# A change to a kernel

A Trainium2 kernel in raw Bass. Each change is traced through the code before it is run; then its result is given, and at the end why.

## The inputs

From the reference program:

~~~python
kernel_name = 'mk_seq_postln_d2_jaxref_r8_6ba805'
~~~

The reference program's inputs, by name, type and shape:

~~~text
L0_attn_inputs: float32 [16, 256, 128]
L0_attn_ln1_g: float32 [128]
L0_attn_ln1_b: float32 [128]
L0_attn_ln2_g: float32 [128]
L0_attn_ln2_b: float32 [128]
L0_attn_tm_mix_k: float32 [128]
L0_attn_tm_mix_v: float32 [128]
L0_attn_tm_mix_r: float32 [128]
L0_attn_tm_Wk: float32 [128, 128]
L0_attn_tm_Wv: float32 [128, 128]
L0_attn_tm_Wr: float32 [128, 128]
L0_attn_time_decay: float32 [128]
L0_attn_time_first: float32 [128]
L0_attn_Wo: float32 [128, 128]
L0_attn_cm_mix_k: float32 [128]
L0_attn_cm_mix_r: float32 [128]
L0_attn_cm_Wk: float32 [128, 512]
L0_attn_cm_Wv: float32 [512, 128]
L0_attn_cm_Wr: float32 [128, 128]
L0_ffn_router_w: float32 [128, 8]
L0_ffn_router_b: float32 [8]
L0_ffn_w1: float32 [8, 128, 1024]
L0_ffn_b1: float32 [8, 1024]
L0_ffn_w2: float32 [8, 512, 128]
L0_ffn_b2: float32 [8, 128]
L1_attn_W_qkv: float32 [128, 384]
L1_attn_qn_w: float32 [128]
L1_attn_kn_w: float32 [128]
L1_attn_W_out: float32 [128, 128]
L1_attn_b_out: float32 [128]
L1_ffn_gamma_x: float32 [128]
L1_ffn_gamma_slot: float32 [128]
L1_ffn_slot_embeds: float32 [8, 64, 128]
L1_ffn_w1: float32 [128, 512]
L1_ffn_w2: float32 [512, 128]
~~~

## The kernel

This version passes the check below. Parts that the changes do not touch are left out, as marked.

~~~python
from contextlib import ExitStack
import concourse.bass as bass
from concourse import mybir
ALU = mybir.AluOpType
ACT = mybir.ActivationFunctionType
F32 = mybir.dt.float32
BF16 = mybir.dt.bfloat16
I32 = mybir.dt.int32
AX = mybir.AxisListType.X
P = 128
U = 2
C_IDENT, C_UPPER, C_BLOCK, C_HEADS = 0, 128, 256, 384
C_FIRST, C_TILE, C_COUNT, C_RESET, C_DIAG, C_END = 400, 408, 448, 480, 736, 752
(V_G1, V_B1, V_G2, V_B2, V_MK, V_MV, V_MR, V_CK, V_CR, V_DECAY, V_FIRST, V_QN, V_N) = range(13)
R_KN, R_BOUT, R_GX, R_GS, R_N = range(5)
class Chain:
    def __init__(self, eng, sem, turn=0, per_turn=0):
        self.eng, self.sem, self.turn, self.per_turn, self.n = eng, sem, turn, per_turn, 0
    def step(self, ins):
        ins.then_inc(self.sem, 1)
        self.n += 1
        return self.n
    def wait(self, n=None):
        n = self.n if n is None else n
        self.eng.wait_ge(self.sem, self.turn * self.per_turn + n if self.per_turn else n)
    def close(self):
        assert self.n == self.per_turn, f"per_turn should be {self.n}"
# ... lines 28 to 30 left out
def two_layer_kernel(nc, x_in, vecs_in, rows_in, consts_in, w, out):
    SEQ, T, D = x_in.shape
# ... lines 33 to 35 left out
    HID = w["cm_Wk"].shape[1]
    HC = HID // P
    E, _, GLU = w["w1"].shape
    XH = GLU // 2
    XC = XH // P
# ... lines 41 to 54 left out
    with ctx:
# ... lines 56 to 59 left out
        def sem(name, scope=ctx):
# ... lines 61 to 66 left out
        def pair(name, scope=ctx):
            return [sem(f"{name}{u}", scope) for u in range(U)]
        def sb(name, shape, dt=F32, scope=ctx):
            return scope.enter_context(nc.sbuf_tensor(name, shape, dt))
        banks = ctx.enter_context(nc.psum_tensor("banks", [P, 8, 512], F32))
        def bank(u, k, lo=0, hi=512):
            return banks[:, 4 * u + k, lo:hi]
# ... lines 74 to 85 left out
        GC = GLU // P
# ... lines 87 to 90 left out
        ffn_w1 = sb("ffn_w1", [P, HID])
# ... lines 92 to 116 left out
        y_stored = pair("expert_rows_stored")
        layer0 = ExitStack()
# ... lines 119 to 126 stand in the diff
        decay = sb("decay", [P, 3], scope=layer0)
        NEG_W, U_PLUS_W, MINUS_U_W = decay[:, 0:1], decay[:, 1:2], decay[:, 2:3]
        exp_decay = sb("exp_decay", [P, 1], scope=layer0)
# ... lines 130 to 136 left out
        cm_w_sem = sem("channel_weights_loaded", rwkv_sems)
        tm_mixed = sem("time_weights_mixed", rwkv_sems)
        cm_mixed = sem("channel_weights_mixed", rwkv_sems)
        rw = ExitStack()
        def bufs(name, shape, dt=F32, scope=rw):
            return [sb(f"{name}{u}", shape, dt, scope) for u in range(U)]
# ... lines 143 to 151 left out
        normed1 = bufs("normed1", [P, NT, D])
        normed2 = bufs("normed2", [P, NT, D])
# ... lines 154 to 159 stand in the diff
        below_peak = bufs("below_peak", [P, 4, T])
        take = bufs("take", [P, 2, 2, T])
# ... lines 162 to 178 left out
        R = {n: pair(n, rwkv_sems) for n in """x_in_loaded x_res_loaded
            var1 var2 var3 rstd1 rstd2 rstd3 normed1_ready normed2_ready normed3_ready
            turned1 turned2 h1_ready h2_ready kv_ready r_ready r_done delta_ready args_ready exps_ready y_ready
            wo_ready x1_ready x01_ready kc_ready relu_ready sq_ready rc_ready rc_done cv_ready
            turned3 xa_cols_ready logits_ready take_ready xa_saved""".split()}
# ... lines 184 to 226 left out
        borders_set = sem("borders_set", rwkv_sems)
# ... lines 228 to 230 left out
        pool_rwkv = {k: sem(f"pool_rwkv{k}", rwkv_sems) for k in (1, 2, 3)}
# ... lines 232 to 236 left out
        def follows(turn):
            return not isinstance(turn, int) or turn > 0
# ... lines 239 to 250 left out
        def bufs(name, shape, dt=F32, scope=ex):
            return [sb(f"{name}{u}", shape, dt, scope) for u in range(U)]
# ... lines 253 to 293 left out
            def step(parts, s, h):
                for u in range(U):
                    if "S" in parts and u < pairs_of(parts, "S"):
                        sp.wait_ge(y_rows_ready[u], s + 2)
                        sp.dma_start(sorted_y[bass.ds((s * U + u) * P, P), :], y_rows[u][:, :]
                                     ).then_inc(y_stored[u], 16)
                    if "W" in parts and not (isinstance(s, int) and (s + 3) * U + u >= USED_TILES):
                        settle(sp, lin_ready[u], s + 2, sp_passed)
                        load_w1(s + 3, (h + 1) % 2, u)
# ... lines 303 to 319 left out
        def experts_tensor(pe):
            def expert_of(turn, u):
                return pe.value_load(tile_expert[0:1, bass.ds(turn * U + u, 1)], min_val=0, max_val=E - 1)
            def step(parts, i, h):
                s = i * 2 + h
                for u in range(U):
                    if "S" in parts and u < pairs_of(parts, "S"):
                        e2 = expert_of(s, u)
                        pe.wait_ge(hidden_ready[u], s + 1)
                        pe.wait_ge(y_rows_ready[u], s + 1)
                        dst = bank(u, 3, 0, D)
                        for c in range(XC):
                            last = pe.matmul(dst, hidden[u][:, c, :], w2[:, bass.ds(e2, 1), c, :].squeeze(1),
                                             start=(c == 0), stop=(c == XC - 1))
                        last.then_inc(down_ready[u], 1)
                    if "F" in parts and u < pairs_of(parts, "F"):
                        parity = (h + 1) % 2
                        pe.wait_ge(w1_loaded[parity][u], (i + (h + 1) // 2) * 16 + 16)
                        pe.wait_ge(xg_cols_ready[u], s + 2)
                        for k, first, done in ((2, XC, gate_in_ready), (1, 0, lin_ready)):
                            for c in range(XC):
                                lo = (first + c) * P
                                last = pe.matmul(bank(u, k, c * P, (c + 1) * P),
                                                 w1[parity][u][:, lo:lo + P], xg_cols[u][:, :],
                                                 start=True, stop=True)
                            last.then_inc(done[u], 1)
                    if u == 0 and "T" in parts:
                        for v in range(U):
                            pe.wait_ge(xg_loaded[h][v], i * 16 + 32)
                            if "F" in parts:
                                pe.wait_ge(xg_cols_ready[v], s + 2)
                            pe.transpose(bank(v, 0, 0, P), xg[h][v][:, :], ident).then_inc(xg_turned[v], 1)
# ... lines 352 to 358 left out
        def experts_scalar(act):
            def step(parts, i, h):
                s = i * 2 + h
                for u in range(U):
                    if "F" in parts and u < pairs_of(parts, "F"):
                        e1 = act.value_load(tile_expert[0:1, bass.ds((s + 1) * U + u, 1)], min_val=0, max_val=E - 1)
                        act.wait_ge(gate_in_ready[u], s + 2)
                        for c in range(XC):
                            act.activation(gate[u][:, c, :], bank(u, 2, c * P, (c + 1) * P), ACT.Sigmoid,
                                           bias=b1_cols[:, bass.ds(e1 * GC + XC + c, 1)]
                                           ).then_inc(gate_ready[u], 1)
                    if "T" in parts:
                        act.wait_ge(xg_turned[u], s + 3)
                        if "F" in parts:
                            act.wait_ge(lin_ready[u], s + 2)
                        act.activation(xg_cols[u][:, :], bank(u, 0, 0, P), ACT.Copy).then_inc(xg_cols_ready[u], 1)
            act.wait_ge(b1_turned, 1)
            act.activation(b1_cols[:, :], bank(1, 1, 0, E * GC), ACT.Copy).then_inc(b1_cols_ready, 1)
# ... lines 377 to 380 left out
        def experts_vector(dve):
            def step(parts, i, h):
                s = i * 2 + h
                for u in range(U):
                    if "S" in parts and u < pairs_of(parts, "S"):
                        e2 = dve.value_load(tile_expert[0:1, bass.ds(s * U + u, 1)], min_val=0, max_val=E - 1)
                        dve.wait_ge(down_ready[u], s + 1)
                        dve.wait_ge(y_stored[u], s * 16 + 16)
                        dve.tensor_tensor(y_rows[u][:, :], bank(u, 3, 0, D),
                                          b2_rows[:, bass.ds(e2, 1), :].squeeze(1), ALU.add
                                          ).then_inc(y_rows_ready[u], 1)
                    if "F" in parts and u < pairs_of(parts, "F"):
                        e1 = dve.value_load(tile_expert[0:1, bass.ds((s + 1) * U + u, 1)], min_val=0, max_val=E - 1)
                        dve.wait_ge(lin_ready[u], s + 2)
                        for c in range(XC):
                            dve.wait_ge(gate_ready[u], (s + 1) * XC + c + 1)
                            last = dve.scalar_tensor_tensor(hidden[u][:, c, :], bank(u, 1, c * P, (c + 1) * P),
                                                            b1_cols[:, bass.ds(e1 * GC + c, 1)], gate[u][:, c, :],
                                                            ALU.add, ALU.mult)
                        last.then_inc(hidden_ready[u], 1)
# ... lines 401 to 407 left out
            c.wait(c.step(dve.tensor_tensor(of_expert[:, :, :], first_of[:, :].unsqueeze(2).to_broadcast(wide),
                                            preference.unsqueeze(1).to_broadcast(wide), ALU.is_equal)))
            c.wait(c.step(dve.tensor_tensor(of_expert[:, :, :], of_expert[:, :, :],
                                            moved[:, :].unsqueeze(1).to_broadcast(wide), ALU.mult)))
            c.wait(c.step(dve.tensor_reduce(moved_by[:, :], of_expert[:, :, :], AX, ALU.add)))
# ... lines 413 to 420 left out
            def step(s, h):
                for u in range(U):
                    row = row_of(s + 4, u)
                    settle(pool, xg_turned[u], s + 3, pool_passed)
                    fetch(row, h, u)
# ... lines 426 to 442 left out
        with nc.Block() as block:
            @block.sync
            def _(sp):
                sp.dma_start(vecs[:, :], vecs_in).then_inc(vecs_in_sem, 16)
                def weights():
                    sp.dma_start(consts[:, :], consts_in).then_inc(consts_in_sem, 16)
# ... lines 449 to 455 stand in the diff
                    sp.dma_start(router_b[:, :], w["router_b"].partition_broadcast(P)).then_inc(router_b_sem, 16)
                def step(parts, n, m, c, r):
                    if "N" in parts:
                        for u in range(U):
                            if parts != "N":
                                sp.wait_ge(R["normed1_ready"][u], n * NT + NT)
                            sp.dma_start(x_in_rows[u][:, :, :], x_rows[bass.ds(n * U + u, 1)].squeeze(0)
                                         ).then_inc(R["x_in_loaded"][u], 16)
                    if parts == "N":
                        weights()
                    if "M" in parts:
                        for u in range(U):
                            sp.wait_ge(R["x01_ready"][u], m + 1)
                            sp.dma_start(x_res[u][:, :, :], x_rows[bass.ds(m * U + u, 1)].squeeze(0)
                                         ).then_inc(R["x_res_loaded"][u], 16)
                    if "R" in parts:
                        for u in range(U):
                            sp.wait_ge(R["normed3_ready"][u], r * NT + NT)
                            sp.dma_start(xa[:, bass.ds((r * U + u) * NT, NT), :], normed3[u][:, :, :]
                                         ).then_inc(R["xa_saved"][u], 16)
                        if follows(r) and parts != "R":
                            sp.wait_ge(scattered, r * 16 * TURN_TILES)
                        for u in range(U if parts != "R" else 0):
                            sp.dma_start(stage[u][:, :, :], normed3[u][:, :, :]).then_inc(stage_ready[u], 16)
                    if parts == "NM":
                        sp.wait_ge(zero_made, 1)
                        sp.dma_start(sorted_x[E * REGION:SORTED_ROWS, :].rearrange("(t p) d -> p t d", p=P),
                                     zeros[:, :].unsqueeze(1).to_broadcast([P, SPARE, D])).then_inc(zeroed_sem, 16)
                    if parts == "NMC":
                        sp.dma_start(b1_rows[:, :], w["b1"].rearrange("e (c f) -> (e c) f", f=P)).then_inc(rows_in_sem, 16)
                        sp.dma_start(rows[:, :, :], rows_in.partition_broadcast(P)).then_inc(rows_in_sem, 16)
                        sp.dma_start(b2_rows[:, :, :], w["b2"].partition_broadcast(P)).then_inc(rows_in_sem, 16)
                        sp.dma_start(w2[:, :, :, :], w["w2"].rearrange("e (c p) d -> p e c d", p=P)
                                     ).then_inc(expert_w_sem, 16)
                        sp.dma_start(w_qkv[:, :], w["W_qkv"]).then_inc(layer1_w_sem, 16)
                        sp.dma_start(w_out[:, :], w["W_out"]).then_inc(layer1_w_sem, 16)
                        sp.dma_start(ffn_w1[:, :], w["ffn_w1"]).then_inc(layer1_w_sem, 16)
                        sp.dma_start(ffn_w2[:, :, :], w["ffn_w2"].rearrange("(c p) d -> p c d", p=P)).then_inc(layer1_w_sem, 16)
                        sp.dma_start(slot_rows[:, :, :], w["slots"].rearrange("(c p) d -> p c d", p=P)).then_inc(layer1_w_sem, 16)
                        sp.dma_start(gx_col[:, :], rows_in[R_GX:R_GX + 1, :].rearrange("o d -> d o")).then_inc(gx_sem, 16)
# ... lines 496 to 499 left out
            def _(pe):
                def turn(dst, src, done):
                    for j in range(NT):
                        last = pe.transpose(dst[:, j * P:(j + 1) * P], src[:, j, :], ident)
                    last.then_inc(done, 1)
                def mixed_columns(dst, h, name, lo, hi):
                    now, before = mixed[name]
                    pe.matmul(dst, now[:, lo:hi], h[:, 1:T + 1], start=True, stop=False)
                    return pe.matmul(dst, before[:, lo:hi], h[:, 0:T], start=False, stop=True)
                def step(parts, n, m, c, r):
                    def keys_and_values(u):
                        pe.wait_ge(R["h1_ready"][u], m + 1)
                        mixed_columns(bank(u, 1, 0, T), h1_cols[u], "tm_Wk", 0, D)
                        mixed_columns(bank(u, 1, T, 2 * T), h1_cols[u], "tm_Wv", 0, D
                                      ).then_inc(R["kv_ready"][u], 1)
                    def time_receptance(u):
                        pe.wait_ge(R["h1_ready"][u], m + 1)
                        if "C" in parts and follows(c):
                            pe.wait_ge(R["rc_done"][u], c)
                        if u == 1 and "R" in parts and follows(r):
                            pe.wait_ge(places_ready, r)
                        mixed_columns(bank(u, 3, 0, T), h1_cols[u], "tm_Wr", 0, D).then_inc(R["r_ready"][u], 1)
                    def turn_second(u):
                        pe.wait_ge(R["normed2_ready"][u], c * NT + NT)
                        pe.wait_ge(R["x01_ready"][u], c + 2)
                        turn(bank(u, 0), normed2[u], R["turned2"][u])
                    def turn_third(u):
                        pe.wait_ge(R["normed3_ready"][u], r * NT + NT)
                        turn(bank(u, 2), normed3[u], R["turned3"][u])
                    def turn_first(u):
                        pe.wait_ge(R["normed1_ready"][u], n * NT + 2 * NT)
                        if "M" in parts:
# ... lines 532 to 538 stand in the diff
                            pe.wait_ge(places_ready, r)
# ... lines 540 to 549 stand in the diff
                                             start=True, stop=True)
                        last.then_inc(R["logits_ready"][u], 1)
                    def channel_values(u):
                        pe.wait_ge(R["sq_ready"][u], c * 2 + 2)
                        for j in range(NT):
                            for k in range(HC):
                                last = pe.matmul(bank(u, 2, j * D, (j + 1) * D),
# ... lines 557 to 559 left out
                    def time_mixing_out(u):
                        pe.wait_ge(R["y_ready"][u], m + 1)
                        for j in range(NT):
                            last = pe.matmul(bank(u, 0, j * D, (j + 1) * D), y_cols[u][:, j * P:(j + 1) * P],
# ... lines 564 to 572 stand in the diff
                            pe.matmul(dst, h2_cols[u][:, 1 + j * P:1 + (j + 1) * P], now[:, :],
                                      start=True, stop=False)
                            last = pe.matmul(dst, h2_cols[u][:, j * P:(j + 1) * P], before[:, :],
                                             start=False, stop=True)
                        last.then_inc(R["rc_ready"][u], 1)
                    def ranks():
                        pe.wait_ge(chosen_ready, r + 1)
                        pe.wait_ge(R["rc_done"][1], c + 1 if "C" in parts else r + 1)
                        def dst(first):
                            return bank(1, 3, T + first * E, T + (TURN_TILES + 1) * E)
                        pe.matmul(dst(0), upper_bf[:, :], chosen[:, :, :].rearrange("p t e -> p (t e)"),
                                  start=True, stop=False, skip_group_check=True)
                        for t in range(TURN_TILES):
                            rest = TURN_TILES - t
                            last = pe.matmul(dst(t + 1).rearrange("p (t e) -> p t e", e=E), ones_bf[:, :],
# ... lines 588 to 590 left out
                    if parts == "N":
                        pe.wait_ge(consts_in_sem, 16)
# ... lines 593 to 599 stand in the diff
                        keys_and_values(0)
                    if "C" in parts:
                        turn_second(0)
                    if "M" in parts:
# ... lines 604 to 606 left out
                    if "C" in parts:
                        turn_second(1)
                    if "M" in parts:
# ... lines 610 to 617 stand in the diff
                    if "R" in parts:
                        turn_third(1)
# ... lines 620 to 628 stand in the diff
                        time_mixing_out(0)
                    elif "R" in parts:
                        ranks()
                    if "C" in parts:
# ... lines 633 to 635 left out
                    if "M" in parts:
# ... lines 637 to 639 left out
                    if "M" in parts and "R" in parts:
# ... lines 641 to 643 left out
                for k in range(SC):
                    last = pe.transpose(bank(0, 1, k * P, (k + 1) * P), slot_rows[:, k, :], ident)
# ... lines 646 to 648 left out
            def _(act):
                act.wait_ge(vecs_in_sem, 16)
                act.activation(exp_decay[:, :], vec(V_DECAY), ACT.Exp).then_inc(decay_exp, 1)
                def normalise(k, t, u, src, dst):
# ... lines 653 to 657 left out
                    for j in range(NT):
                        act.activation(dst[u][:, j, :], src[u][:, j, :], ACT.Identity,
                                       bias=shift[u][:, j:j + 1], scale=rstd[u][:, j:j + 1]
                                       ).then_inc(R[f"normed{k}_ready"][u], 1)
                def step(parts, n, m, c, r):
                    def below(u, which, sign, offset):
                        act.activation(below_peak[u][:, which, :], delta[u][:, :], ACT.Relu,
                                       bias=offset, scale=sign).then_inc(R["args_ready"][u], 1)
                    def shares_taken(u):
# ... lines 667 to 670 left out
                        act.activation(take[u][:, :, 1, :], below_peak[u][:, 0:2, :], ACT.Exp, scale=-1.0
                                       ).then_inc(R["exps_ready"][u], 1)
                    def shares_kept(u):
# ... lines 674 to 676 left out
                        act.activation(keep_state[u][:, :, :],
                                       below_peak[u][:, KEEP_STATE:KEEP_STATE + 1, :].to_broadcast([P, 2, T]),
                                       ACT.Exp, scale=-1.0).then_inc(R["exps_ready"][u], 1)
# ... lines 680 to 687 stand in the diff
                        act.wait_ge(R["turned1"][u], n + 1)
                        act.activation(h1_cols[u][:, 1:T + 1], bank(u, 1, 0, T), ACT.Identity,
                                       bias=vec(V_B1), scale=vec(V_G1)).then_inc(R["h1_ready"][u], 1)
                    def third_columns(u):
                        act.wait_ge(R["turned3"][u], r + 1)
                        act.activation(xa_cols[u][:, :], bank(u, 2, 0, T), ACT.Copy
                                       ).then_inc(R["xa_cols_ready"][u], 1)
                    def time_gate(u):
                        act.wait_ge(R["r_ready"][u], m + 1)
                        act.activation(r_tanh[u][:, :], bank(u, 3, 0, T), ACT.Tanh, scale=0.5
                                       ).then_inc(R["r_done"][u], 1)
                    def channel_gate(u):
                        act.wait_ge(R["rc_ready"][u], c + 1)
                        act.activation(rc_tanh[u][:, :, :], by_rows(bank(u, 3, 0, T)), ACT.Tanh, scale=0.5
                                       ).then_inc(R["rc_done"][u], 1)
                    def relus(u, half):
                        act.wait_ge(R["kc_ready"][u], c * HC + 2 * half + 2)
                        act.activation(k_relu[u][:, 2 * half:2 * half + 2, :],
                                       bank(u, 3 - half).rearrange("p (k t) -> p k t", t=T), ACT.Relu
# ... lines 707 to 717 left out
                            act.wait_ge(slot_sq_ready, k + 1)
# ... lines 719 to 733 stand in the diff
                        shares_taken(1)
                    if "R" in parts:
                        normalise(3, r, 1, gated, normed3)
                    if "M" in parts:
# ... lines 738 to 740 left out
                    if "C" in parts:
# ... lines 742 to 750 left out
                    if "C" in parts:
# ... lines 752 to 756 left out
                    if "C" in parts:
                        normalise(3, c, 0, gated, normed3)
                    if "M" in parts:
# ... lines 760 to 762 left out
                    if "M" in parts:
# ... lines 764 to 767 left out
                act.activation(slot_cols[:, :], bank(0, 1), ACT.Copy)
                experts_scalar(act)
            @block.gpsimd
            def _(pool):
# ... lines 772 to 776 left out
                pool.memset(zeros[:, :], 0.0).then_inc(zero_made, 1)
                pool.wait_ge(ones_made, 5)
# ... lines 779 to 784 stand in the diff
                for e in range(E):
                    pool.memset(place[:, TURN_TILES, e:e + 1], float(e * REGION)).then_inc(borders_set, 1)
                    pool.memset(region[:, e:e + 1], float(e * REGION)).then_inc(borders_set, 1)
# ... lines 788 to 791 left out
                def norm_scales(p, mean_var, rstd, shift, e, wide, done):
                    p.step(pool.tensor_tensor(rstd, mean_var[:, :, 1], eps[:, e, 0:wide], ALU.add))
                    p.step(pool.tensor_scalar(shift, mean_var[:, :, 0], -1.0, None, ALU.mult))
                    p.wait()
                    p.step(pool.tensor_tensor(rstd, rstd, neg_half[:, 0:wide], ALU.pow))
                    p.wait()
                    pool.tensor_tensor(shift, shift, rstd, ALU.mult).then_inc(done, 1)
# ... lines 799 to 805 stand in the diff
                        pool.wait_ge(places_ready, r + 1)
                        if follows(r):
# ... lines 808 to 811 left out
                        while half:
                            q.wait()
                            q.step(pool.tensor_tensor(own_place[:, :, 0:half], own_place[:, :, 0:half],
                                                      own_place[:, :, half:2 * half], ALU.add))
                            half //= 2
                        q.wait()
                        if follows(r):
# ... lines 819 to 839 left out
                    if parts == "CR":
                        q = Chain(pool, pool_slots)
# ... lines 842 to 844 left out
                        q.wait()
                        pool.tensor_tensor(slot_sq[:, :, 0], slot_sq[:, :, 1], neg_half[:, 0:SC], ALU.pow
# ... lines 847 to 852 stand in the diff
                            pool.wait_ge(R["var1"][u], n * NT + NT)
                        norm_scales(p1, both_mean_var[:, :, :, :].rearrange("p u j k -> p (u j) k"),
                                    both_rstd[:, :, :].rearrange("p u j -> p (u j)"),
                                    both_shift[:, :, :].rearrange("p u j -> p (u j)"), EPS_TM, U * NT, R["rstd1"][0])
                    if "M" in parts:
                        cross(0)
                    if "R" in parts and "C" in parts and follows(r):
                        scatter(r - 1, 1)
                    if "M" in parts:
                        cross(1)
                    if "C" in parts:
                        to_rstd(p3, 3, EPS_LN, c, 0)
                    if "M" in parts:
# ... lines 866 to 869 left out
                    if "C" in parts:
                        to_rstd(p3, 3, EPS_LN, c, 1)
                    if "R" in parts and "M" not in parts:
# ... lines 873 to 877 left out
            def _(dve):
                def mix_weights(names, done):
                    for n in names:
                        now, before = mixed[n]
                        c = prep.step(dve.tensor_scalar(now[:, :], before[:, :], vec(mix_of[n]), None, ALU.mult))
                        prep.wait(c)
                        dve.tensor_tensor(before[:, :], before[:, :], now[:, :], ALU.subtract).then_inc(done, 1)
                prep = Chain(dve, vec_prep)
                dve.wait_ge(vecs_in_sem, 16)
                dve.wait_ge(decay_exp, 1)
                prep.step(dve.tensor_scalar(NEG_W, exp_decay[:, :], -1.0, None, ALU.mult))
                prep.wait()
# ... lines 890 to 896 stand in the diff
                    dve.sem_inc(R["xa_saved"][u], 16)
                    dve.sem_inc(stage_ready[u], 16)
# ... lines 899 to 906 left out
                def highest(q, m, u):
                    dve.wait_ge(R["kv_ready"][u], m + 1)
                    return q.step(dve.tensor_tensor_scan(peak[u][:, 1:T + 1], NEG_W.to_broadcast([P, T]),
                                                         bank(u, 1, 0, T), -1e38, ALU.add, ALU.max))
                def exponents(q, u, highest_run):
                    q.wait(highest_run)
                    dve.scalar_tensor_tensor(delta[u][:, :], bank(u, 1, 0, T), vec(V_FIRST), peak[u][:, 0:T],
                                             ALU.add, ALU.subtract).then_inc(R["delta_ready"][u], 1)
                def take_values(m, u):
                    v = bank(u, 1, T, 2 * T)
# ... lines 917 to 920 left out
                def run_state(q, m, u):
                    dve.wait_ge(R["take_ready"][u], m + 1)
                    dve.wait_ge(R["exps_ready"][u], m * 3 + 2)
                    return q.step(dve.tensor_tensor_scan(state[u][:, 1:2 * T + 1],
                                                         keep_state[u][:, :, :].rearrange("p s t -> p (s t)"),
                                                         take[u][:, 1, :, :].rearrange("p s t -> p (s t)"),
                                                         0.0, ALU.mult, ALU.add))
                def kept_part(q, m, u, state_run):
                    dve.wait_ge(R["exps_ready"][u], m * 3 + 3)
                    q.wait(state_run)
# ... lines 931 to 933 left out
                def both_parts(q, u, kept):
                    q.wait(kept)
                    return q.step(dve.tensor_tensor(frac[u][:, :, :], frac[u][:, :, :], take[u][:, 0, :, :], ALU.add))
                def multiplied(q, u, both):
                    q.wait(both)
                    return q.step(dve.tensor_tensor(product[u][:, :], frac[u][:, 1, 0:T // 2],
                                                    frac[u][:, 1, T // 2:T], ALU.mult))
                def inverse(q, u, product_run):
                    q.wait(product_run)
                    return q.step(dve.reciprocal(recip[u][:, :], product[u][:, :]))
                def receive(q, m, u):
                    dve.wait_ge(R["r_done"][u], m + 1)
                    dve.wait_ge(pool_rwkv[2], m * (POOL_VALUES + 3 * U) + u + 1)
                    return q.step(dve.scalar_tensor_tensor(crossed[u][:, :], r_tanh[u][:, :], 1.0,
                                                           crossed[u][:, :], ALU.add, ALU.mult))
                def mixed_values(q, u, received):
                    q.wait(received)
# ... lines 951 to 960 left out
                def best_logit(q):
                    q.wait(2)
                    q.step(dve.tensor_reduce(best[:, :], logits[:, :, :], AX, ALU.max))
                def candidates(q):
                    q.wait(3)
                    q.step(dve.tensor_tensor(candidate[:, :, :], logits[:, :, :],
                                             best[:, :].unsqueeze(2).to_broadcast(wide), ALU.is_ge))
                def preferences(q):
                    q.wait(4)
                    q.step(dve.tensor_tensor(candidate[:, :, :], candidate[:, :, :],
                                             preference.unsqueeze(1).to_broadcast(wide), ALU.mult))
                def first_candidate(q, r):
                    q.wait(5)
                    q.step(dve.tensor_reduce(first_of[:, bass.ds(r * TURN_TILES, TURN_TILES)], candidate[:, :, :], AX, ALU.max))
                def choice(q, r):
                    q.wait(6)
# ... lines 977 to 989 left out
                def own_places(q):
                    dve.wait_ge(places_ready, TURNS)
                    dve.wait_ge(pool_place, (TURNS - 1) * PLACE_STEPS)
                    q.wait(q.step(dve.tensor_tensor(own_place[:, :, :], place[:, 0:TURN_TILES, :],
                                                    chosen[:, 0:TURN_TILES, :], ALU.mult)))
                    q.wait(q.step(dve.tensor_reduce(last_place[:, :], own_place[:, :, :], AX, ALU.add)))
                    dve.tensor_copy(last_slots[:, :], last_place[:, :]).then_inc(slots_ready, 1)
                    dve.tensor_copy(place_f[:, TILES - TURN_TILES:TILES], last_place[:, :])
                def first_sum(q, m, u):
                    dve.wait_ge(R["wo_ready"][u], m + 1)
                    dve.wait_ge(R["x_res_loaded"][u], m * 16 + 16)
                    dve.tensor_tensor(x1[u][:, :, :], x_res[u][:, :, :], by_rows(bank(u, 0, 0, T)),
                                      ALU.add).then_inc(R["x1_ready"][u], 1)
                def sum_with_input(u):
                    dve.scalar_tensor_tensor(x01[u][:, :, :], x_res[u][:, :, :], 2.0, by_rows(bank(u, 0, 0, T)),
                                             ALU.mult, ALU.add).then_inc(R["x01_ready"][u], 1)
# ... lines 1006 to 1008 left out
                def gate_values(q, c, u):
                    dve.wait_ge(R["rc_done"][u], c + 1)
                    dve.wait_ge(R["cv_ready"][u], c + 1)
                    return q.step(dve.scalar_tensor_tensor(gated[u][:, :, :], rc_tanh[u][:, :, :], 1.0,
                                                           by_rows(bank(u, 2, 0, T)), ALU.add, ALU.mult))
                def second_sum(q, c, u, gate):
                    dve.wait_ge(R["x01_ready"][u], c + 2)
                    q.wait(gate)
                    return q.step(dve.scalar_tensor_tensor(gated[u][:, :, :], gated[u][:, :, :], 0.5,
                                                           x01[u][:, :, :], ALU.mult, ALU.add))
                def second_stats(q, u, added):
                    q.wait(added)
                    return stats(q, 3, gated, u)
                def step(parts, n, m, c, r):
                    qn = Chain(dve, vec_n, n, U * NT)
                    qm = Chain(dve, vec_m, m, VALUE_STEPS)
                    qc = Chain(dve, vec_c, c, 8)
                    qr = Chain(dve, vec_r, r, 6) if "R" in parts else None
                    if "M" in parts:
# ... lines 1028 to 1032 left out
                    if "M" in parts:
# ... lines 1034 to 1038 left out
                    if "M" in parts:
# ... lines 1040 to 1043 left out
                    if parts == "N":
                        dve.wait_ge(tm_w_sem, 48)
# ... lines 1046 to 1052 stand in the diff
                        dve.tensor_copy(ident_bf[:, :], ident)
                        dve.tensor_copy(upper_bf[:, :], consts[:, C_UPPER:C_UPPER + P])
                    if "M" in parts:
# ... lines 1056 to 1066 left out
                    if "M" in parts:
# ... lines 1068 to 1070 left out
                    if "M" in parts:
# ... lines 1072 to 1077 left out
                    if "C" in parts:
# ... lines 1079 to 1081 left out
                    if "C" in parts:
# ... lines 1083 to 1085 left out
                    if "C" in parts:
# ... lines 1087 to 1135 left out
                def then(ins):
                    c.wait(c.step(ins))
# ... lines 1138 to 1165 left out
        def bufs(name, shape, dt=F32, scope=l1):
            return [sb(f"{name}{u}", shape, dt, scope) for u in range(U)]
# ... lines 1168 to 1227 left out
        S = {n: pair(n, l1) for n in names}
# ... lines 1229 to 1254 left out
        with nc.Block() as block:
            @block.sync
            def _(sp):
                def step(at, parts):
                    if "C" in parts:
                        u, n = at(-2)
                        sp.wait_ge(S["final_ready"][u], n * NT + NT)
                        sp.dma_start(out_rows[bass.ds(n * 2 + u, 1)].squeeze(0), final[u][:, :, :]
                                     ).then_inc(S["final_stored"][u], 16)
# ... lines 1264 to 1267 left out
            def _(pe):
# ... lines 1269 to 1272 left out
                def step(at, parts):
# ... lines 1274 to 1393 left out
                    if f:
# ... lines 1395 to 1401 left out
                        for s in range(SC):
                            dst = banks[:, 4 + s // 2, P + (s % 2) * N129:P + (s % 2 + 1) * N129]
# ... lines 1404 to 1476 left out
            def _(pool):
# ... lines 1478 to 1487 left out
                def step(at, parts):
                    a = "A" in parts
                    ua, na = at(1)
                    def to_rstd(u, var_sem, value, mv, dst, done, c):
                        pool.wait_ge(var_sem, value)
                        c.step(pool.tensor_tensor(dst[u][:, :], mv[u][:, :, 1], eps[:, EPS_LN, 0:NT], ALU.add))
                        c.wait()
                        pool.tensor_tensor(dst[u][:, :], dst[u][:, :], neg_half[:, 0:NT], ALU.pow).then_inc(done, 1)
# ... lines 1496 to 1503 left out
                    if a:
# ... lines 1505 to 1508 left out
                        c.wait()
# ... lines 1510 to 1515 left out
                    if "F" in parts:
# ... lines 1517 to 1519 left out
                        pool.tensor_tensor(x_kept[u][:, :, :], xc[u][:, :, :], zeros[:, :].unsqueeze(1).to_broadcast([P, NT, D]),
                                           ALU.add).then_inc(S["kept"][u], 1)
                    if "E" in parts and a:
                        normal_e()
                    if a:
# ... lines 1525 to 1532 left out
                        c.wait()
# ... lines 1534 to 1540 left out
            def _(dve):
# ... lines 1542 to 1553 left out
                def normalised(dst, src, mean_var, rstd, done, at=0):
                    for j in range(NT):
                        dve.tensor_scalar(dst[:, j, 0:D], src[:, j, :], mean_var[:, j, 0:1],
                                          rstd[:, at + j:at + j + 1], ALU.subtract, ALU.mult).then_inc(done, 1)
                def indices(u, n):
                    dve.tensor_copy(y_idx[u][:, :], slot_of[:, tile_of(u, n)]).then_inc(S["idx_ready"][u], 1)
                def step(at, parts):
# ... lines 1561 to 1572 left out
                    if a:
                        dve.wait_ge(S["qk_squared"][ua], na + 1)
                        dve.tensor_reduce(qk_sq[ua][:, :].rearrange("p (m j) -> p j m", j=NT),
                                          qk_squares[ua][:, :, :].rearrange("p j (m d) -> p j m d", d=D),
                                          AX, ALU.add).then_inc(S["qk_sq_ready"][ua], 1)
# ... lines 1578 to 1585 left out
                    if a:
# ... lines 1587 to 1595 left out
                        ca.wait()
# ... lines 1597 to 1615 left out
                    if a:
# ... lines 1617 to 1619 left out
                        ca.wait()
                        ca.step(dve.reciprocal(norm_inv[ua][:, :, :], norm_inv[ua][:, :, :]))
                        ca.wait()
# ... lines 1623 to 1626 left out
                    if e:
# ... lines 1628 to 1630 left out
                        ce.wait()
# ... lines 1632 to 1640 left out
                    if a:
# ... lines 1642 to 1645 left out
                        ca.wait()
# ... lines 1647 to 1663 left out
                    if f:
# ... lines 1665 to 1668 left out
                        cf.wait()
# ... lines 1670 to 1673 left out
                    if b:
# ... lines 1675 to 1678 left out
                        cb.wait()
# ... lines 1680 to 1683 left out
                        cb.wait()
# ... lines 1685 to 1735 left out
~~~

## The check

Each version is built for the chip and then run in the instruction-level simulator with its race detector on. The run must end, and the outputs must be finite and agree with the reference within bounds. A version can fail by a data race, a semaphore race, a deadlock, NaN or inf, wrong values, a read of memory that it has not written, or a refusal by the build. The simulator fills memory that was never written with NaN and refuses most reads of bytes that still belong to an earlier tile.

## Change 1, to the kernel above

~~~diff
--- before.py
+++ after.py
@@ -119,8 +119,10 @@
         def vec(k):
             return vecs[:, k:k + 1]
         mixed = {n: (sb(f"{n}_now", [P, c], scope=layer0), sb(f"{n}_before", [P, c], scope=layer0))
-                 for n, c in (("tm_Wk", D), ("tm_Wv", D), ("tm_Wr", D), ("cm_Wk", HID), ("cm_Wr", D))}
-        mix_of = {"tm_Wk": V_MK, "tm_Wv": V_MV, "tm_Wr": V_MR, "cm_Wk": V_CK, "cm_Wr": V_CR}
+                 for n, c in (("tm_Wk", D), ("tm_Wv", D), ("tm_Wr", D), ("cm_Wr", D))}
+        cm_wk = sb("cm_wk", [P, HID], scope=layer0)
+        key_mix = sb("key_mix", [P, 4], scope=layer0)
+        mix_of = {"tm_Wk": V_MK, "tm_Wv": V_MV, "tm_Wr": V_MR, "cm_Wr": V_CR}
         wo = sb("wo", [P, D], scope=layer0)
         cm_wv = sb("cm_wv", [P, HC, D], scope=layer0)
         router_w = sb("router_w", [P, E], scope=layer0)
@@ -154,6 +156,9 @@
         normed3 = bufs("normed3", [P, NT, D])
         h1_cols = bufs("h1_cols", [P, T + 1])
         h2_cols = bufs("h2_cols", [P, T + 1])
+        key_now = bufs("key_now", [P, T])
+        key_before = bufs("key_before", [P, T + 1])
+        key_cols = bufs("key_cols", [P, T])
         peak = bufs("peak", [P, T + 1])
         delta = bufs("delta", [P, T])
         TAKE_OUT, TAKE_STATE, KEEP_STATE, KEEP_OUT = range(4)
@@ -449,7 +454,8 @@
                     for n in ("tm_Wk", "tm_Wv", "tm_Wr"):
                         sp.dma_start(mixed[n][1][:, :], w[n]).then_inc(tm_w_sem, 16)
                     sp.dma_start(wo[:, :], w["Wo"]).then_inc(cm_w_sem, 16)
-                    for n in ("cm_Wk", "cm_Wr"):
+                    sp.dma_start(cm_wk[:, :], w["cm_Wk"]).then_inc(cm_w_sem, 16)
+                    for n in ("cm_Wr",):
                         sp.dma_start(mixed[n][1][:, :], w[n]).then_inc(cm_w_sem, 16)
                     sp.dma_start(cm_wv[:, :, :], w["cm_Wv"].rearrange("(c p) d -> p c d", p=P)).then_inc(rwkv_w_sem, 16)
                     sp.dma_start(router_w[:, :], w["router_w"]).then_inc(rwkv_w_sem, 16)
@@ -532,7 +538,7 @@
                             pe.wait_ge(R["take_ready"][u], m + 1)
                         turn(bank(u, 1), normed1[u], R["turned1"][u])
                     def first_keys(u):
-                        pe.wait_ge(R["h2_ready"][u], c + 1)
+                        pe.wait_ge(pool_rwkv[3], c * (U + 3 * U) + u + 1)
                         if "M" in parts:
                             pe.wait_ge(R["r_done"][u], m + 1)
                         elif u == 1 and "R" in parts:
@@ -540,10 +546,14 @@
                         for k in (0, 1):
                             channel_keys(u, k, bank(u, 3, k * T, (k + 1) * T))
                     def other_keys(u):
+                        if "R" in parts:
+                            pe.wait_ge(R["xa_cols_ready"][u], r + 1)
                         for k in (2, 3):
                             channel_keys(u, k, bank(u, 2, (k - 2) * T, (k - 1) * T))
                     def token_logits(u):
                         pe.wait_ge(R["xa_cols_ready"][u], r + 1)
+                        if "C" in parts:
+                            pe.wait_ge(R["h2_ready"][u], c * 2 + 2)
                         for j in range(NT):
                             last = pe.matmul(bank(u, 0, T + j * E, T + (j + 1) * E),
                                              xa_cols[u][:, j * P:(j + 1) * P], router_w[:, :],
@@ -564,9 +574,11 @@
                                              wo[:, :], start=True, stop=True)
                         last.then_inc(R["wo_ready"][u], 1)
                     def channel_keys(u, k, dst):
-                        mixed_columns(dst, h2_cols[u], "cm_Wk", k * P, (k + 1) * P).then_inc(R["kc_ready"][u], 1)
+                        pe.matmul(dst, cm_wk[:, k * P:(k + 1) * P], key_cols[u][:, :], start=True, stop=True
+                                  ).then_inc(R["kc_ready"][u], 1)
                     def receptance(u):
                         pe.wait_ge(R["relu_ready"][u], c * 2 + 1)
+                        pe.wait_ge(R["h2_ready"][u], c * 2 + 2)
                         now, before = mixed["cm_Wr"]
                         for j in range(NT):
                             dst = bank(u, 3, j * D, (j + 1) * D)
@@ -593,7 +605,7 @@
                     if parts == "NM":
                         pe.wait_ge(tm_mixed, 3)
                     if parts == "NMC":
-                        pe.wait_ge(cm_mixed, 2)
+                        pe.wait_ge(cm_mixed, 1)
                         pe.wait_ge(rwkv_w_sem, 32)
                     if "M" in parts:
                         time_receptance(0)
@@ -610,8 +622,6 @@
                         time_receptance(1)
                     if "C" in parts:
                         first_keys(0)
-                    if "R" in parts:
-                        token_logits(0)
                     if "C" in parts:
                         first_keys(1)
                         other_keys(0)
@@ -620,9 +630,12 @@
                     if "C" in parts:
                         receptance(0)
                     if "R" in parts:
+                        token_logits(0)
+                    if "C" in parts:
+                        other_keys(1)
+                    if "R" in parts:
                         token_logits(1)
                     if "C" in parts:
-                        other_keys(1)
                         channel_values(0)
                         receptance(1)
                     if "M" in parts:
@@ -680,8 +693,13 @@
                         act.wait_ge(R["args_ready"][u], m * 4 + 4)
                         act.activation(keep_out[u][:, :], below_peak[u][:, KEEP_OUT, :], ACT.Exp, scale=-1.0
                                        ).then_inc(R["exps_ready"][u], 1)
+                    def key_parts(u):
+                        act.wait_ge(R["turned2"][u], c + 1)
+                        act.activation(key_now[u][:, :], bank(u, 0, 0, T), ACT.Identity,
+                                       bias=key_mix[:, 1:2], scale=key_mix[:, 0:1])
+                        act.activation(key_before[u][:, 1:T + 1], bank(u, 0, 0, T), ACT.Identity,
+                                       bias=key_mix[:, 3:4], scale=key_mix[:, 2:3]).then_inc(R["h2_ready"][u], 1)
                     def second_columns(u):
-                        act.wait_ge(R["turned2"][u], c + 1)
                         act.activation(h2_cols[u][:, 1:T + 1], bank(u, 0, 0, T), ACT.Identity,
                                        bias=vec(V_B2), scale=vec(V_G2)).then_inc(R["h2_ready"][u], 1)
                     def first_columns(u):
@@ -719,15 +737,19 @@
                     if "M" in parts:
                         time_gate(0)
                     if "C" in parts:
-                        second_columns(0)
+                        key_parts(0)
                     if "M" in parts:
                         shares_taken(0)
+                    if "C" in parts:
+                        key_parts(1)
+                    if "M" in parts:
                         shares_kept(0)
                     if "R" in parts:
                         third_columns(0)
                     if "M" in parts:
                         time_gate(1)
                     if "C" in parts:
+                        second_columns(0)
                         second_columns(1)
                         relus(0, 0)
                     if "M" in parts:
@@ -779,6 +801,7 @@
                 for u in range(U):
                     pool.memset(h1_cols[u][:, 0:1], 0.0).then_inc(borders_set, 1)
                     pool.memset(h2_cols[u][:, 0:1], 0.0).then_inc(borders_set, 1)
+                    pool.memset(key_before[u][:, 0:1], 0.0).then_inc(borders_set, 1)
                     pool.memset(peak[u][:, 0:1], -1e38).then_inc(borders_set, 1)
                     pool.memset(state[u][:, 0:1], 0.0).then_inc(borders_set, 1)
                 pool.memset(chosen[:, TURN_TILES, :], 0.0).then_inc(borders_set, 1)
@@ -799,7 +822,7 @@
                 def step(parts, n, m, c, r):
                     p1 = Chain(pool, pool_rwkv[1], n, 3)
                     p2 = Chain(pool, pool_rwkv[2], m, POOL_VALUES + 3 * U)
-                    p3 = Chain(pool, pool_rwkv[3], c, 3 * U)
+                    p3 = Chain(pool, pool_rwkv[3], c, U + 3 * U)
                     def find_places(r):
                         turn_tiles = bass.ds(r * TURN_TILES, TURN_TILES)
                         q = Chain(pool, pool_place, r, PLACE_STEPS)
@@ -847,6 +870,12 @@
                                            ).then_inc(slot_rms_ready, 1)
                     if "R" in parts and "C" in parts and follows(r):
                         find_places(r - 1)
+                    if "C" in parts:
+                        for u in range(U):
+                            pool.wait_ge(R["h2_ready"][u], c * 2 + 1)
+                            p3.step(pool.tensor_tensor(key_cols[u][:, :], key_now[u][:, :], key_before[u][:, 0:T],
+                                                       ALU.add))
+                    if "R" in parts and "C" in parts and follows(r):
                         scatter(r - 1, 0)
                     if "N" in parts:
                         for u in range(U):
@@ -890,7 +919,10 @@
                 prep.step(dve.tensor_tensor(U_PLUS_W, NEG_W, vec(V_FIRST), ALU.add))
                 prep.wait()
                 prep.step(dve.tensor_scalar(MINUS_U_W, U_PLUS_W, -1.0, None, ALU.mult))
-                dve.wait_ge(borders_set, 4 * U + 1 + 2 * E)
+                for k, v in ((0, V_G2), (1, V_B2)):
+                    prep.wait(prep.step(dve.tensor_scalar(key_mix[:, k:k + 1], vec(v), vec(V_CK), None, ALU.mult)))
+                    prep.step(dve.tensor_tensor(key_mix[:, 2 + k:3 + k], vec(v), key_mix[:, k:k + 1], ALU.subtract))
+                dve.wait_ge(borders_set, 5 * U + 1 + 2 * E)
                 for u in range(U):
                     dve.sem_inc(R["normed1_ready"][u], NT)
                     dve.sem_inc(R["x01_ready"][u], 1)
@@ -1046,7 +1078,7 @@
                         mix_weights(("tm_Wk", "tm_Wv", "tm_Wr"), tm_mixed)
                         dve.wait_ge(cm_w_sem, 48)
                         prep.step(dve.tensor_scalar(wo[:, :], wo[:, :], 0.5, None, ALU.mult))
-                        mix_weights(("cm_Wk", "cm_Wr"), cm_mixed)
+                        mix_weights(("cm_Wr",), cm_mixed)
                         prep.wait()
                         dve.wait_ge(router_b_sem, 16)
                         dve.wait_ge(consts_in_sem, 16)
~~~

### Trace

1. Hunks in order.
- Per u: `key_now` [P,T], `key_before` [P,T+1], `key_cols` [P,T].
- SP: `cm_wk` is loaded on `cm_w_sem`.
- PE `first_keys`: waits `pool_rwkv[3]` instead of `h2_ready`. `other_keys` gains a wait on `xa_cols_ready`; `token_logits` and `receptance` gain `h2_ready` c*2+2.
- PE `channel_keys`: one matmul replaces an accumulating pair. The `cm_mixed` target becomes 1. `token_logits(0)` moves after `receptance(0)`, and `other_keys(1)` moves ahead of `token_logits(1)`.
- ACT: `key_parts` is new, `second_columns` moves later, and `h2_ready` gets two increments per turn.
- Pool: one more border memset per u; `p3` has U+3U steps; a key addition is placed between `find_places` and `scatter`.
- DVE: `key_mix` is made, the border count is 5U+1+2E, and only `cm_Wr` is mixed.

2. Does the algebra hold? The old key was (W·ck)ᵀh(t) + (W−W·ck)ᵀh(t−1), with h = g·x+b. DVE makes column 0 = g·ck, column 2 = g−g·ck, column 1 = b·ck and column 3 = b−b·ck. `key_parts` uses scale 0 / bias 1 for now and scale 2 / bias 3 for before. The shifted addition over `key_before[:, 0:T]` gives the same input to the raw weight. Column 0 must be 0, as `h2_cols[:, 0:1]` was; the new memset writes it. Column T is written and not read. Values agree up to fp32 rounding.

3. Who orders the memset before Pool's own read, as Pool program order is no barrier? Borders: per u `h1`, `h2`, `key_before`, `peak`, `state` = 5, so 10, plus `chosen` 1, plus 2E. DVE waits for exactly `5 * U + 1 + 2 * E`, then seeds semaphores and computes. Pool's read waits `h2_ready`, downstream of that DVE work. The count and the chain both fit.

4. Are `key_mix` bytes complete before ACT reads them? Inside the loop, each product is waited before its subtraction. The subtractions have numbered increments, and later `prep.wait` calls in `mix_weights` wait for the running total. PE waits `tm_mixed` and later `cm_mixed`, each incremented by DVE subtractions issued after those waits. `turned2` follows on PE, and ACT waits it. This also covers visibility.

5. Weight load: `cm_w_sem` gets `wo`, `cm_wk`, `cm_Wr` = 48. DVE waits 48 before mixing `cm_Wr`, which increments `cm_mixed` once; PE waits 1. The raw `cm_wk` is therefore loaded before PE's first `first_keys`, in "NMC".

6. `h2_ready` by turn. c=0: `key_parts` gives 1 and `second_columns` gives 2. Pool waits 1, and PE waits 2 in `receptance`. c=1: 3 and 4, waits 3 and 4, the latter in `token_logits` too. Last turn c: 2c+1 and 2c+2. All increments come from ACT in program order. The `key_now` activation has no increment of its own, but the following one on the same queue has; the Trainium skill's page "TensorE: Matmul & The Clock Gate" calls the ACT queue strict FIFO, and that `key_before` activation issues after it.

7. `pool_rwkv[3]`: the key steps are 1 and 2, then `to_rstd` adds 3 for each u, total 8 = `U + 3 * U`. PE waits c*8+1 and c*8+2: 1,2; 9,10; and so on. Step 9 is numbered after the whole preceding turn, whose chain steps are waited inside `norm_scales`. Can u=1's addition fill u=0's wait? Both come from one Pool queue. A join over all eight cores closes each instruction, and each core takes its share of u=0 before u=1, so u=1 cannot finish first.

8. Reuse of the key buffers. For turn c+1 ACT rewrites `key_now` and `key_before`. In turn c ACT has passed `relus` for each u, which wait `kc_ready`; PE incremented that only after waiting Pool's addition. Pool rewrites `key_cols` after `h2_ready` 2(c+1)+1, issued by ACT after all four keys' `kc_ready` had been consumed, hence after the PE reads. Both reuses close by this route.

9. PSUM bank (u,0): `second_columns` now reads it late. Candidates to collide are `token_logits` writing columns from T in the same bank, `time_mixing_out`, and the next turn's `turn_second`. The first waits `h2_ready` c*2+2 when "C" is present. `time_mixing_out` for u and the next turn's `turn_second(u)` follow `receptance(u)`, which waits the same value. The full bank rule is respected rather than only the column split.

10. PSUM bank (u,2): `turn_third` writes, `third_columns` reads, `other_keys` overwrites. The old order had `token_logits` supply the wait; now `other_keys` waits `xa_cols_ready` r+1 itself. Bank (u,3): the `r_done` and `places_ready` waits remain. Two `start=True` matmuls at [0,T) and [T,2T) clear only bits, and the finished first half keeps its data.

11. Can a cycle arise? PE: `turn_second(0)`, `turn_second(1)`, `time_receptance(1)`, `first_keys(0)`. ACT reaches `key_parts(1)` after `shares_taken(0)`, and PE issues `turn_second(1)` before the keys, so Pool can proceed. Pool first passes `find_places(r-1)`, which needs `places_ready` r. With M, `time_receptance(1)` already demanded this before `first_keys(0)`. In "CR" `first_keys(0)` newly depends on it through Pool; the DVE lines for places are left out, but in steady turns they must come before DVE needs key results, since PE held the keys behind the same wait.

12. `first_keys(1)` needs `r_done[1]`: ACT `time_gate(1)` after `third_columns(0)`; none of these needs Pool's later work in the printed lines. `relus(0, 0)` follows `second_columns(1)`, whose input was already turned. `other_keys(1)` needs `third_columns(1)`; the old PE order also had `token_logits(1)` waiting that before `other_keys(1)`, so ACT cannot have put `relus(1, 1)` ahead of it. The later `token_logits(0)` needs DVE to have given ACT its shares for u=1 before waiting for `logits_ready[0]`; the DVE lines deciding this are left out.

13. Space: with T=256 and HID=512, 2048 B leave and about 6.2 KB come per partition, net near 4 KB. The total cannot be formed. Pool's operands are all SBUF fp32; the ACT biases are [P,1] in SBUF. All legal.

14. Weighing: no printed line shows a missing order or a wrong count. The riskiest new access is ACT's late read of bank (u,0) beside router logits, closed by `pe.wait_ge(R["h2_ready"][u], c * 2 + 2)`. What remains is a possible cycle through unprinted DVE or ACT order, or space. The forecast is that the version passes.

Verdict before the run: it passes the check (chance of passing: 80 in 100).

### Result

The version passed the check. It also gave the right result on a Trainium2 chip.

## Why change 1 passed

A near version failed with a data race:

~~~text
PsumBankConflict: PSUM bank conflict (core 0): PE WRITE(banks) and the earlier Activation READ(banks) both use PSUM bank 0, partitions 0-31, and nothing orders them: the earlier instruction is Activation instruction #92 and engine PE is only synchronized with Activation instructions through #90.
Prior Instruction I-1653 : ACT Activation out=[dt.float32@h2_cols0_set+1:[[257, 128], [1, 256]]] in=[dt.float32@banks_set:[[4096, 128], [1, 256]], dt.float32@vecs_set+3:[[12, 128], [1, 1]], dt.float32@vecs_set+2:[[12, 128], [1, 1]], 0] func=ActivationFunctionType.Identity  update:S[h2_ready0]++1
[cut]
~~~

From that version to this one:

~~~diff
--- before.py
+++ after.py
@@ -547,8 +547,12 @@
                             channel_keys(u, k, bank(u, 3, k * T, (k + 1) * T))
                     def other_keys(u):
+                        if "R" in parts:
+                            pe.wait_ge(R["xa_cols_ready"][u], r + 1)
                         for k in (2, 3):
                             channel_keys(u, k, bank(u, 2, (k - 2) * T, (k - 1) * T))
                     def token_logits(u):
                         pe.wait_ge(R["xa_cols_ready"][u], r + 1)
+                        if "C" in parts:
+                            pe.wait_ge(R["h2_ready"][u], c * 2 + 2)
                         for j in range(NT):
                             last = pe.matmul(bank(u, 0, T + j * E, T + (j + 1) * E),
@@ -619,6 +623,4 @@
                     if "C" in parts:
                         first_keys(0)
-                    if "R" in parts:
-                        token_logits(0)
                     if "C" in parts:
                         first_keys(1)
@@ -629,7 +631,10 @@
                         receptance(0)
                     if "R" in parts:
+                        token_logits(0)
+                    if "C" in parts:
+                        other_keys(1)
+                    if "R" in parts:
                         token_logits(1)
                     if "C" in parts:
-                        other_keys(1)
                         channel_values(0)
                         receptance(1)
~~~

The tightest place is PSUM bank (u,0). `second_columns(u)` now reads it late, and `token_logits(u)` writes other columns of the same bank. The rule comes from the PSUM page and the message: two engines on one bank and quadrant must be ordered, even at disjoint columns.

In the near version `token_logits(0)` stood right after `first_keys(0)` and waited only `xa_cols_ready`, set by `third_columns(0)`. In a turn with all of M, C and R, ACT then issues `third_columns(0)`, `time_gate(1)`, `second_columns(0)`. That matches PE being synchronized through #90 while the reader is #92, with output `h2_cols0` and `update:S[h2_ready0]++1`. The PE instruction is not named, but of the printed PE writes to `bank(0, 0)` only `token_logits(0)` fits: `turn_second(0)` comes before this read in its turn, and `time_mixing_out(0)` and the next turn's `turn_second(0)` follow `receptance(0)`, which waits `h2_ready` c*2+2. Any PE write after `first_keys(1)` would also have waited `r_done[1]`, the activation between.

Here `pe.wait_ge(R["h2_ready"][u], c * 2 + 2)` orders the write. For u=0 the same wait in `receptance(0)` now also comes first; for u=1 `token_logits(1)` precedes `receptance(1)`, but its `xa_cols_ready` wait, set by `third_columns(1)`, which ACT issues after `second_columns(1)`, already orders the write. Moving the logits took away the order that `token_logits` gave bank (u,2), and `other_keys` restores it with its own `xa_cols_ready` wait. In the kernel before the change, `first_keys` waited `h2_ready` c+1 before the logits.

The trace in hindsight. The forecast was right. Step 9 decided it: it named the logits write against the late ACT read and the wait that closes it. The recounts hold: 10 + 1 + 2E borders, 2 + 6 = 8 Pool steps, `h2_ready` 1 and 2, then 3 and 4, and 6168 B added against 2048 B removed.

Step 6 covers `key_now` by a later activation's increment; the simulator accepted it and the chip result was right. Steps 11 and 12 rested partly on unprinted DVE and ACT lines, and step 13 had no total. The pass settles the doubts about a cycle and about space.

To carry over. When an activation's read of a PSUM bank is moved later, list every PE write to that bank, other columns included, and check that each waits for the new last read. When a matmul is moved away, check which later writes relied on the waits it carried.
